# Tap matrices shipped as 32-row bands and expanded by the Pool engine, with later x loads limited to the data rows and a pre-broadcast bias

A Trainium2 kernel in raw Bass, reviewed for correctness before it was run.

## The reference

~~~python
import numpy as np
import jax
import jax.numpy as jnp
def _softmax(x, axis=-1):
    return jax.nn.softmax(x, axis=axis)
def _gelu(x):
    return jax.nn.gelu(x, approximate=True)
def _silu(x):
    return jax.nn.silu(x)
def _sigmoid(x):
    return jax.nn.sigmoid(x)
def _layernorm(x, axis=-1, eps=1e-5):
    m = jnp.mean(x, axis=axis, keepdims=True)
    v = jnp.var(x, axis=axis, keepdims=True)
    return (x - m) / jnp.sqrt(v + eps)
def _scatter_add(tgt, idx, src, axis=0):
    return tgt.at[idx].add(src)
def _segment_sum(src, seg, n):
    return jax.ops.segment_sum(src, seg, n)
kernel_name = 'mk_conv_preact_d1_conv_nchw384_624409'
def setup_inputs(seed: int = 0):
    np.random.seed(seed)
    _w = jnp.asarray
    def _rec_inputs():
        import jax
        import jax.numpy as jnp
        _gk = jax.random.key(seed)
        x = -0.0001476 + 0.9999 * jax.random.normal(jax.random.fold_in(_gk, 1), (32, 384, 56, 56), jnp.float32)
        return x
    x = _rec_inputs()
    def _L0_conv_setup():
        import jax, jax.numpy as jnp
        import numpy as np
        B, C, H, W = (32, 384, 56, 56)
        key = jax.random.key(seed)
        k1, k2, k3 = jax.random.split(key, 3)
        x = jax.random.normal(k1, (B, C, H, W), dtype=jnp.float32)
        weight = jax.random.normal(k2, (C, 1, H, 1), dtype=jnp.float32) * 0.02
        bias = jax.random.normal(k3, (C,), dtype=jnp.float32)
        return {'x': x, 'weight': weight, 'bias': bias}
    _L0_conv_all = _L0_conv_setup()
    _L0_conv_in = {k: v for k, v in _L0_conv_all.items() if k in ('weight', 'bias', )}
    del _L0_conv_all
    return {
        "x": x,
        "L0_conv_weight": _L0_conv_in["weight"],
        "L0_conv_bias": _L0_conv_in["bias"],
    }
def reference(x, L0_conv_weight, L0_conv_bias):
    import jax
    import jax.numpy as jnp
    def _L0_conv_ref(x, weight, bias):
        import jax, jax.numpy as jnp
        import numpy as np
        B, C, H, W = (32, 384, 56, 56)
        x_cat = jnp.concatenate([x, x[:, :, :-1, :]], axis=2)
        out = jax.lax.conv_general_dilated(x_cat, weight, window_strides=(1, 1), padding='VALID', dimension_numbers=('NCHW', 'OIHW', 'NCHW'), feature_group_count=x.shape[1])
        return out + bias[None, :, None, None]
    def _gn(v, G=32, eps=1e-5):
        B_, C_, H_, W_ = v.shape
        g = v.reshape(B_, G, C_ // G, H_, W_)
        m = jnp.mean(g, axis=(2, 3, 4), keepdims=True)
        s = jnp.var(g, axis=(2, 3, 4), keepdims=True)
        return ((g - m) / jnp.sqrt(s + eps)).reshape(v.shape)
    def _ln_c(v, eps=1e-6):
        m = jnp.mean(v, axis=1, keepdims=True)
        s = jnp.var(v, axis=1, keepdims=True)
        return (v - m) / jnp.sqrt(s + eps)
    def _ln_t(v, eps=1e-5):
        m = jnp.mean(v, axis=-1, keepdims=True)
        s = jnp.var(v, axis=-1, keepdims=True)
        return (v - m) / jnp.sqrt(s + eps)
    def _to_tokens(v):
        B_, C_, H_, W_ = v.shape
        return v.reshape(B_, C_, H_ * W_).transpose(0, 2, 1)
    def _from_tokens(t, like):
        B_, C_, H_, W_ = like.shape
        return t.transpose(0, 2, 1).reshape(B_, C_, H_, W_)
    x = x + _L0_conv_ref(_gn(x), L0_conv_weight, L0_conv_bias)
    return x
_drawn_inputs = setup_inputs
def setup_inputs(seed=0):
    import zlib
    import numpy as np
    out = dict(_drawn_inputs(seed))
    spreads = {}
    factors = {}
    for name, (base, spread) in spreads.items():
        noise = np.random.default_rng([zlib.crc32(name.encode()), seed]).standard_normal(out[name].shape)
        drawn = base * np.exp(spread * noise) if base else spread * noise
        out[name] = jnp.asarray(drawn.astype(out[name].dtype))
    for name, factor in factors.items():
        out[name] = (out[name] * factor).astype(out[name].dtype)
    return out
~~~

## The kernel before

This version passed the check below.

~~~python
import itertools
from contextlib import ExitStack
import concourse.bass as bass
from concourse import mybir
ALU = mybir.AluOpType
ACT = mybir.ActivationFunctionType
AXIS = mybir.AxisListType
F32 = mybir.dt.float32
B, C, H, W = 32, 384, 56, 56
GROUPS = 32
CG = C // GROUPS
EPS = 1e-5
PAR = 2
P = 128
SIDE = P // PAR
EDGE = SIDE - H
DATA = PAR * H
BP = 8
HALVES = 2
CH = CG // HALVES
ROW = CH * W
FREE = BP * ROW
N = BP * W
UNITS = GROUPS * B // (PAR * BP)
PER_GROUP = UNITS // GROUPS
COUNT = CG * H * W
SUBS = HALVES * BP * 2
BLOCK = SIDE * CG
RUN = H * CG
TAPS = PAR * BLOCK
XS = 6
NS = 2
RS = 4
BANKS = 6
KEEP = 4
LEAD_STATS = 3
LEAD_COEF = 2
LEAD_NORM = 1
DVE_CH = (0, 2, 4, 6, 8, 10)
ACT_CH = (1, 3, 5, 7, 9, 11)
def through(channels, u, c):
    return u * len(channels) + sum(k <= c for k in channels)
def build(nc, x, taps, bias, out):
    with ExitStack() as ctx:
        def sb(name, shape):
            return ctx.enter_context(nc.sbuf_tensor(name, shape, F32))
        def psum(name, shape):
            return ctx.enter_context(nc.psum_tensor(name, shape, F32))
        def sem(name):
            return ctx.enter_context(nc.semaphore(name))
        xt = sb("xt", [P, XS, HALVES, FREE])
        xn = sb("xn", [P, NS, HALVES, FREE])
        kept = sb("kept", [P, KEEP, N])
        runs = sb("runs", [P, 2, TAPS])
        bias_all = sb("bias_all", [P, C])
        neg_mean = sb("neg_mean", [P, P])
        avg = sb("avg", [P, P])
        avg_dev = sb("avg_dev", [P, P])
        eps = sb("eps", [P, 1])
        warm = sb("warm", [P, 1])
        three_halves = sb("three_halves", [P, BP])
        st = sb("st", [P, RS, HALVES, BP, 6])
        mpart = sb("mpart", [P, BP, 2])
        msum = sb("msum", [P, RS, BP])
        nmean = sb("nmean", [P, RS, BP])
        dev = sb("dev", [P, RS, SUBS])
        var = sb("var", [P, RS, BP])
        std = sb("std", [P, RS, BP])
        r0 = sb("r0", [P, RS, BP])
        hv = sb("hv", [P, BP])
        newt = sb("newt", [P, BP])
        rstd = sb("rstd", [P, RS, BP])
        shift = sb("shift", [P, RS, BP])
        conv = [psum(f"conv{p}", [P, 512]) for p in range(BANKS)]
        p_mean = psum("p_mean", [P, 512])
        p_var = psum("p_var", [P, 512])
        x_loaded = [[sem(f"x_loaded{s}_{h}") for h in range(HALVES)] for s in range(XS)]
        out_stored = [[sem(f"out_stored{s}_{h}") for h in range(HALVES)] for s in range(XS)]
        taps_loaded = [sem(f"taps_loaded{s}") for s in range(2)]
        bias_loaded = sem("bias_loaded")
        consts_set = sem("consts_set")
        runs_zeroed = sem("runs_zeroed")
        taps_laid = sem("taps_laid")
        pool_link = sem("pool_link")
        stats_ready = sem("stats_ready")
        msum_ready = sem("msum_ready")
        mean_ready = sem("mean_ready")
        nmean_ready = sem("nmean_ready")
        dev_ready = sem("dev_ready")
        pvar_ready = sem("pvar_ready")
        var_ready = sem("var_ready")
        std_ready = sem("std_ready")
        r0_ready = sem("r0_ready")
        coef_ready = sem("coef_ready")
        norm_ready = sem("norm_ready")
        conv_ready = sem("conv_ready")
        dve_taken = sem("dve_taken")
        act_evicted = sem("act_evicted")
        pool_added = sem("pool_added")
        def channel_of(tile, slot, c):
            half = tile[0:P, slot, c // CH, :].rearrange("k (b c w) -> k b c w", b=BP, c=CH)
            return half[:, :, c % CH, :]
        def bias_of(u, c):
            k = u // PER_GROUP * CG + c
            return bias_all[:, k:k + 1]
        def kept_of(u, c):
            return kept[:, (through(ACT_CH, u, c) - 1) % KEEP, :].rearrange("k (b w) -> k b w", b=BP)
        def bank(c):
            return conv[c % BANKS][:, 0:N]
        def bank_bw(c):
            return bank(c).rearrange("k (b w) -> k b w", b=BP)
        block = ctx.enter_context(nc.Block())
        @block.sync
        def _(sp):
            def load(n, h):
                if n >= UNITS:
                    return
                if n >= XS:
                    sp.wait_ge(out_stored[n % XS][h], 16 * (n // XS))
                sp.dma_start(xt[:, n % XS, h, :], x[n, :, h, :]).then_inc(x_loaded[n % XS][h], 16)
            def load_taps(g):
                sp.dma_start(runs[SIDE:P, g % 2, BLOCK:BLOCK + RUN], taps[g]).then_inc(taps_loaded[g % 2], 16)
            def store(u, h):
                last = (h + 1) * CH - 1
                sp.wait_ge(dve_taken, through(DVE_CH, u, last))
                sp.wait_ge(pool_added, through(ACT_CH, u, last))
                sp.dma_start(out[u, :, h, :], xt[EDGE:EDGE + DATA, u % XS, h, :]).then_inc(out_stored[u % XS][h], 16)
            for h in range(HALVES):
                load(0, h)
            for h in range(HALVES):
                load(1, h)
            sp.wait_ge(runs_zeroed, 1)
            load_taps(0)
            sp.dma_start(bias_all[:], bias.broadcast_to([P, C])).then_inc(bias_loaded, 16)
            for n in range(2, XS):
                for h in range(HALVES):
                    load(n, h)
                if n == 3:
                    load_taps(1)
            for u in range(UNITS):
                for h in range(HALVES):
                    store(u, h)
                    g = u // PER_GROUP + 2
                    if h == 1 and u % PER_GROUP == PER_GROUP - 1 and g < GROUPS:
                        load_taps(g)
                    if u >= 1:
                        load(u - 1 + XS, h)
            for s in range(XS):
                for h in range(HALVES):
                    sp.wait_ge(out_stored[s][h], 16 * len(range(s, UNITS, XS)))
        @block.gpsimd
        def _(pool):
            link = itertools.count(1)
            def chained(ins):
                ins.then_inc(pool_link, 1)
                pool.wait_ge(pool_link, next(link))
            chained(nc.gpsimd.memset(neg_mean[:], -1.0 / (H * SUBS // BP)))
            chained(nc.gpsimd.memset(avg[:], 1.0 / COUNT))
            chained(nc.gpsimd.memset(avg_dev[:], 1.0 / (H * SUBS // BP)))
            for m in (neg_mean, avg, avg_dev):
                chained(nc.gpsimd.memset(m[:, 0:EDGE], 0.0))
                chained(nc.gpsimd.memset(m[:, EDGE + DATA:P], 0.0))
                for first in (EDGE, SIDE):
                    cols = m[:, first:first + H]
                    chained(nc.gpsimd.affine_select(out=cols, in_=cols, compare_op=ALU.is_ge, fill=0.0,
                                                    base=-first, pattern=[[0, H]], channel_multiplier=1))
                    chained(nc.gpsimd.affine_select(out=cols, in_=cols, compare_op=ALU.is_ge, fill=0.0,
                                                    base=first + H - 1, pattern=[[0, H]], channel_multiplier=-1))
            nc.gpsimd.memset(three_halves[:], 1.5).then_inc(consts_set, 1)
            pool.wait_ge(consts_set, 2)
            def add_means(n):
                r = n % RS
                pool.wait_ge(stats_ready, n + 1)
                chained(nc.gpsimd.tensor_tensor(
                    mpart[:], st[:, r, 0, :, :].rearrange("k b (e f) -> k b e f", e=2)[:, :, :, 1],
                    st[:, r, 1, :, :].rearrange("k b (e f) -> k b e f", e=2)[:, :, :, 1], ALU.add))
                nc.gpsimd.tensor_tensor(msum[:, r, :], mpart[:, :, 0], mpart[:, :, 1], ALU.add
                                        ).then_inc(msum_ready, 1)
            def deviations(n):
                r = n % RS
                pool.wait_ge(nmean_ready, n + 1)
                d = dev[:, r, :].rearrange("k (h b e) -> k h b e", h=HALVES, b=BP)
                for h in range(HALVES):
                    means = st[:, r, h, :, :].rearrange("k b (e f) -> k b e f", e=2)[:, :, :, 1]
                    nm = nmean[:, r, :].rearrange("k (b o) -> k b o", o=1).broadcast_to([P, BP, 2])
                    ins = nc.gpsimd.tensor_tensor(d[:, h], means, nm, ALU.add)
                    ins.then_inc(pool_link, 1)
                    top = next(link)
                pool.wait_ge(pool_link, top)
                nc.gpsimd.tensor_tensor(dev[:, r, :], dev[:, r, :], dev[:, r, :], ALU.mult).then_inc(dev_ready, 1)
            def newton(n):
                r = n % RS
                pool.wait_ge(var_ready, n + 1)
                chained(nc.gpsimd.tensor_scalar(hv[:], var[:, r, :], EPS, -0.5, ALU.add, ALU.mult))
                pool.wait_ge(r0_ready, n + 1)
                chained(nc.gpsimd.tensor_tensor(newt[:], r0[:, r, :], r0[:, r, :], ALU.mult))
                chained(nc.gpsimd.tensor_tensor(newt[:], newt[:], hv[:], ALU.mult))
                chained(nc.gpsimd.tensor_tensor(newt[:], newt[:], three_halves[:], ALU.add))
                chained(nc.gpsimd.tensor_tensor(rstd[:, r, :], newt[:], r0[:, r, :], ALU.mult))
                nc.gpsimd.tensor_tensor(shift[:, r, :], nmean[:, r, :], rstd[:, r, :], ALU.mult
                                        ).then_inc(coef_ready, 1)
            def add_x(u, c):
                pool.wait_ge(act_evicted, through(ACT_CH, u, c))
                cell = channel_of(xt, u % XS, c)
                nc.gpsimd.tensor_tensor(cell, cell, kept_of(u, c), ALU.add).then_inc(pool_added, 1)
            for n in range(LEAD_COEF):
                add_means(n)
                deviations(n)
                newton(n)
            add_means(LEAD_COEF)
            for u in range(UNITS):
                n = u + LEAD_COEF
                add_x(u, ACT_CH[0])
                if n < UNITS:
                    deviations(n)
                for c in ACT_CH[1:4]:
                    add_x(u, c)
                if n < UNITS:
                    newton(n)
                add_x(u, ACT_CH[4])
                if n + 1 < UNITS:
                    add_means(n + 1)
                add_x(u, ACT_CH[5])
        @block.vector
        def _(dve):
            nc.vector.memset(eps[:], EPS).then_inc(consts_set, 1)
            nc.vector.memset(runs[:], 0.0).then_inc(runs_zeroed, 1)
            def stats(n, k0, k1):
                for k in range(k0, k1):
                    h, b = k // BP, k % BP
                    if b == 0:
                        dve.wait_ge(x_loaded[n % XS][h], 16 * (n // XS) + 16)
                    ins = nc.vector.bn_stats(st[:, n % RS, h, b, :], xt[0:P, n % XS, h, b * ROW:(b + 1) * ROW])
                if k1 == HALVES * BP:
                    ins.then_inc(stats_ready, 1)
            def lay_out(g):
                dve.wait_ge(taps_loaded[g % 2], 16 * (g // 2 + 1))
                side = runs[SIDE:P, g % 2, BLOCK:BLOCK + RUN]
                nc.vector.tensor_copy(runs[0:SIDE, g % 2, 0:RUN], side)
                nc.vector.tensor_copy(runs[0:SIDE, g % 2, RUN:BLOCK], side[:, 0:BLOCK - RUN]).then_inc(taps_laid, 1)
            def add_vars(n):
                dve.wait_ge(pvar_ready, n + 1)
                parts = p_var[:, n % RS * SUBS:(n % RS + 1) * SUBS]
                nc.vector.tensor_reduce(var[:, n % RS, :], parts.rearrange("k (h b e) -> k b h e", h=HALVES, b=BP),
                                        AXIS.XY, ALU.add).then_inc(var_ready, 1)
            def invert(n):
                dve.wait_ge(std_ready, n + 1)
                nc.vector.reciprocal(r0[:, n % RS, :], std[:, n % RS, :]).then_inc(r0_ready, 1)
            def take(u, c):
                dve.wait_ge(conv_ready, u * CG + c + 1)
                cell = channel_of(xt, u % XS, c)
                nc.vector.scalar_tensor_tensor(out=cell, in0=bank_bw(c), scalar=bias_of(u, c), in1=cell,
                                               op0=ALU.add, op1=ALU.add).then_inc(dve_taken, 1)
            ALL = HALVES * BP
            stats(0, 0, ALL)
            stats(1, 0, ALL // 2)
            add_vars(0)
            stats(1, ALL // 2, ALL * 3 // 4)
            invert(0)
            stats(1, ALL * 3 // 4, ALL)
            lay_out(0)
            stats(2, 0, ALL // 2)
            add_vars(1)
            stats(2, ALL // 2, ALL * 3 // 4)
            invert(1)
            stats(2, ALL * 3 // 4, ALL)
            dve.wait_ge(bias_loaded, 16)
            ends = (3, 6, 8, 11, 13, 16)
            for u in range(UNITS):
                for k, c in enumerate(DVE_CH):
                    if u + LEAD_STATS < UNITS:
                        stats(u + LEAD_STATS, ends[k - 1] if k else 0, ends[k])
                    take(u, c)
                    if k == 1 and u % PER_GROUP == PER_GROUP - 1 and u + 1 < UNITS:
                        lay_out((u + 1) // PER_GROUP)
                    if u + LEAD_COEF < UNITS:
                        if k == 3:
                            add_vars(u + LEAD_COEF)
                        if k == 4:
                            invert(u + LEAD_COEF)
        @block.scalar
        def _(act):
            def negmean(n):
                act.wait_ge(mean_ready, n + 1)
                nc.scalar.copy(nmean[:, n % RS, :], p_mean[:, n % RS * BP:(n % RS + 1) * BP]
                               ).then_inc(nmean_ready, 1)
            def root(n):
                act.wait_ge(var_ready, n + 1)
                nc.scalar.activation(std[:, n % RS, :], var[:, n % RS, :], ACT.Sqrt, bias=eps[:, 0:1]
                                     ).then_inc(std_ready, 1)
            def normalize(n, b0, b1):
                if b0 == 0:
                    act.wait_ge(coef_ready, n + 1)
                    if n >= NS:
                        act.wait_ge(conv_ready, (n - NS + 1) * CG)
                for b in range(b0, b1):
                    part = slice(b * ROW, (b + 1) * ROW)
                    ins = nc.scalar.activation(xn[:, n % NS, :, part], xt[0:P, n % XS, :, part], ACT.Identity,
                                               scale=rstd[:, n % RS, b:b + 1], bias=shift[:, n % RS, b:b + 1])
                if b1 == BP:
                    ins.then_inc(norm_ready, 1)
            def evict(u, c):
                act.wait_ge(conv_ready, u * CG + c + 1)
                if through(ACT_CH, u, c) > KEEP:
                    act.wait_ge(pool_added, through(ACT_CH, u, c) - KEEP)
                nc.scalar.activation(kept_of(u, c), bank_bw(c), ACT.Identity, bias=bias_of(u, c)
                                     ).then_inc(act_evicted, 1)
            act.wait_ge(consts_set, 2)
            nc.scalar.activation(warm[:], eps[:], ACT.Sqrt)
            negmean(0)
            root(0)
            negmean(1)
            normalize(0, 0, 2)
            root(1)
            normalize(0, 2, BP)
            act.wait_ge(bias_loaded, 16)
            for u in range(UNITS):
                n, m = u + LEAD_NORM, u + LEAD_COEF
                if n < UNITS:
                    normalize(n, 0, 2)
                evict(u, ACT_CH[0])
                if m < UNITS:
                    negmean(m)
                if n < UNITS:
                    normalize(n, 2, 4)
                evict(u, ACT_CH[1])
                if n < UNITS:
                    normalize(n, 4, 5)
                evict(u, ACT_CH[2])
                if n < UNITS:
                    normalize(n, 5, 7)
                evict(u, ACT_CH[3])
                if m < UNITS:
                    root(m)
                if n < UNITS:
                    normalize(n, 7, BP)
                for c in ACT_CH[4:]:
                    evict(u, c)
        @block.tensor
        def _(pe):
            def mean(n):
                pe.wait_ge(msum_ready, n + 1)
                nc.tensor.matmul(p_mean[:, n % RS * BP:(n % RS + 1) * BP], neg_mean[:], msum[:, n % RS, :],
                                 start=True, stop=True).then_inc(mean_ready, 1)
            def variance(n):
                r = n % RS
                dst = p_var[:, r * SUBS:(r + 1) * SUBS]
                squares = st[:, r].rearrange("k h b (e f) -> k (h b e) f", e=2)[:, :, 2]
                pe.wait_ge(dev_ready, n + 1)
                nc.tensor.matmul(dst, avg[:], squares, start=True, stop=False)
                nc.tensor.matmul(dst, avg_dev[:], dev[:, r, :], start=False, stop=True).then_inc(pvar_ready, 1)
            def convolve(u, c):
                if c == 0:
                    pe.wait_ge(norm_ready, u + 1)
                    if u % PER_GROUP == 0:
                        pe.wait_ge(taps_laid, u // PER_GROUP + 1)
                before = u * CG + c - BANKS
                if before >= 0:
                    v, k = before // CG, before % CG
                    if k in DVE_CH:
                        pe.wait_ge(dve_taken, through(DVE_CH, v, k))
                    else:
                        pe.wait_ge(act_evicted, through(ACT_CH, v, k))
                lay = runs[:, u // PER_GROUP % 2, :].rearrange("k (m c) -> k m c", c=CG)
                nc.tensor.matmul(bank(c), lay[:, :, c], channel_of(xn, u % NS, c), start=True, stop=True
                                 ).then_inc(conv_ready, 1)
            pe.wait_ge(consts_set, 2)
            for n in range(LEAD_COEF):
                mean(n)
                variance(n)
            for u in range(UNITS):
                n = u + LEAD_COEF
                for c in range(CG):
                    convolve(u, c)
                    if n < UNITS:
                        if c == 2:
                            mean(n)
                        if c == 5:
                            variance(n)
def kernel(x, L0_conv_weight, L0_conv_bias):
    import numpy as np
    import concourse.bacc as bacc
    from concourse.bass_utils import run_bass_kernel_spmd
    x = np.asarray(x)
    xs = x.reshape(PER_GROUP, BP, PAR, GROUPS, HALVES, CH, H, W).transpose(3, 0, 2, 6, 4, 1, 5, 7)
    xs = np.ascontiguousarray(xs).reshape(UNITS, PAR, H, HALVES, FREE)
    padded = np.zeros((UNITS, P, HALVES, FREE), np.float32)
    padded[:, EDGE:SIDE] = np.roll(xs[:, 0], -EDGE, axis=1)
    padded[:, SIDE:SIDE + H] = xs[:, 1]
    w = np.asarray(L0_conv_weight).reshape(GROUPS, CG, H)
    lag = (np.arange(SIDE)[:, None] - np.arange(H)[None, :]) % H
    ws = np.ascontiguousarray(np.take(w, lag, axis=2).transpose(0, 2, 3, 1).reshape(GROUPS, SIDE, RUN))
    bs = np.ascontiguousarray(np.asarray(L0_conv_bias).reshape(1, C))
    nc = bacc.Bacc("TRN2", target_bir_lowering=False, num_devices=1)
    arrays = {"x": padded, "taps": ws, "bias": bs}
    aps = [nc.dram_tensor(k, a.shape, F32, kind="ExternalInput").ap() for k, a in arrays.items()]
    out = nc.dram_tensor("out", (UNITS, DATA, HALVES, FREE), F32, kind="ExternalOutput").ap()
    build(nc, *aps, out)
    got = run_bass_kernel_spmd(nc, [arrays], core_ids=[0]).results[0]["out"]
    got = got.reshape(UNITS, PAR, H, HALVES, FREE)
    got = np.stack([np.roll(got[:, 0], EDGE, axis=1), got[:, 1]], axis=1)
    got = got.reshape(GROUPS, PER_GROUP, PAR, H, HALVES, BP, CH, W).transpose(1, 5, 2, 0, 4, 6, 3, 7)
    return np.ascontiguousarray(got).reshape(B, C, H, W)
~~~

## The change

The change cuts DMA traffic. The taps of four groups now arrive as one full 128-partition DMA of 32 lag rows per group, and the Pool engine rebuilds the 64-row side from them with one direct copy and one column-rotated copy. Loads after the first six units skip the 16 padding rows, which stay zero because the padding columns of the tap matrix and the padding rows of the bias are now zero. The bias arrives already replicated over the partitions.

~~~diff
--- before.py
+++ after.py
@@ -27,8 +27,13 @@
 SUBS = HALVES * BP * 2
 BLOCK = SIDE * CG
 RUN = H * CG
 TAPS = PAR * BLOCK
+SKIP = EDGE * CG
+QUAD = 32
+TURN = (H - QUAD) * CG
+PER_CHUNK = P // QUAD
+CHUNKS = GROUPS // PER_CHUNK
 XS = 6
 NS = 2
 RS = 4
 BANKS = 6
@@ -50,8 +55,9 @@
             return ctx.enter_context(nc.semaphore(name))
         xt = sb("xt", [P, XS, HALVES, FREE])
         xn = sb("xn", [P, NS, HALVES, FREE])
         kept = sb("kept", [P, KEEP, N])
+        raw = sb("raw", [P, 2, RUN])
         runs = sb("runs", [P, 2, TAPS])
         bias_all = sb("bias_all", [P, C])
         neg_mean = sb("neg_mean", [P, P])
         avg = sb("avg", [P, P])
@@ -76,8 +82,9 @@
         p_var = psum("p_var", [P, 512])
         x_loaded = [[sem(f"x_loaded{s}_{h}") for h in range(HALVES)] for s in range(XS)]
         out_stored = [[sem(f"out_stored{s}_{h}") for h in range(HALVES)] for s in range(XS)]
         taps_loaded = [sem(f"taps_loaded{s}") for s in range(2)]
+        taps_spread = sem("taps_spread")
         bias_loaded = sem("bias_loaded")
         consts_set = sem("consts_set")
         runs_zeroed = sem("runs_zeroed")
         taps_laid = sem("taps_laid")
@@ -116,11 +123,14 @@
                 if n >= UNITS:
                     return
                 if n >= XS:
                     sp.wait_ge(out_stored[n % XS][h], 16 * (n // XS))
-                sp.dma_start(xt[:, n % XS, h, :], x[n, :, h, :]).then_inc(x_loaded[n % XS][h], 16)
-            def load_taps(g):
-                sp.dma_start(runs[SIDE:P, g % 2, BLOCK:BLOCK + RUN], taps[g]).then_inc(taps_loaded[g % 2], 16)
+                rows = slice(EDGE, EDGE + DATA) if n >= XS else slice(0, P)
+                sp.dma_start(xt[rows, n % XS, h, :], x[n, rows, h, :]).then_inc(x_loaded[n % XS][h], 16)
+            def load_taps(j):
+                if j >= 2:
+                    sp.wait_ge(taps_spread, PER_CHUNK * (j - 1))
+                sp.dma_start(raw[:, j % 2, :], taps[j]).then_inc(taps_loaded[j % 2], 16)
             def store(u, h):
                 last = (h + 1) * CH - 1
                 sp.wait_ge(dve_taken, through(DVE_CH, u, last))
                 sp.wait_ge(pool_added, through(ACT_CH, u, last))
@@ -128,22 +138,20 @@
             for h in range(HALVES):
                 load(0, h)
             for h in range(HALVES):
                 load(1, h)
-            sp.wait_ge(runs_zeroed, 1)
             load_taps(0)
-            sp.dma_start(bias_all[:], bias.broadcast_to([P, C])).then_inc(bias_loaded, 16)
+            sp.dma_start(bias_all[:], bias[:, :]).then_inc(bias_loaded, 16)
             for n in range(2, XS):
                 for h in range(HALVES):
                     load(n, h)
-                if n == 3:
-                    load_taps(1)
+            load_taps(1)
             for u in range(UNITS):
                 for h in range(HALVES):
                     store(u, h)
-                    g = u // PER_GROUP + 2
-                    if h == 1 and u % PER_GROUP == PER_GROUP - 1 and g < GROUPS:
-                        load_taps(g)
+                    j = u // (PER_CHUNK * PER_GROUP) + 2
+                    if h == 1 and u % (PER_CHUNK * PER_GROUP) == (PER_CHUNK - 1) * PER_GROUP and j < CHUNKS:
+                        load_taps(j)
                     if u >= 1:
                         load(u - 1 + XS, h)
             for s in range(XS):
                 for h in range(HALVES):
@@ -198,16 +206,33 @@
                 chained(nc.gpsimd.tensor_tensor(newt[:], newt[:], three_halves[:], ALU.add))
                 chained(nc.gpsimd.tensor_tensor(rstd[:, r, :], newt[:], r0[:, r, :], ALU.mult))
                 nc.gpsimd.tensor_tensor(shift[:, r, :], nmean[:, r, :], rstd[:, r, :], ALU.mult
                                         ).then_inc(coef_ready, 1)
+            def spread(g):
+                j = g // PER_CHUNK
+                if g % PER_CHUNK == 0:
+                    pool.wait_ge(taps_loaded[j % 2], 16 * (j // 2 + 1))
+                if g >= 2:
+                    pool.wait_ge(conv_ready, (g - 1) * PER_GROUP * CG)
+                else:
+                    pool.wait_ge(runs_zeroed, 1)
+                q = g % PER_CHUNK * QUAD
+                near = runs[SIDE:SIDE + QUAD, g % 2, BLOCK:BLOCK + RUN]
+                far = runs[SIDE + QUAD:P, g % 2, BLOCK:BLOCK + RUN]
+                chained(nc.gpsimd.tensor_copy(near, raw[q:q + QUAD, j % 2, :]))
+                chained(nc.gpsimd.tensor_copy(far[:, 0:RUN - TURN], raw[q:q + QUAD, j % 2, TURN:RUN]))
+                nc.gpsimd.tensor_copy(far[:, RUN - TURN:RUN], raw[q:q + QUAD, j % 2, 0:TURN]).then_inc(taps_spread, 1)
+                pool.wait_ge(taps_spread, g + 1)
             def add_x(u, c):
                 pool.wait_ge(act_evicted, through(ACT_CH, u, c))
                 cell = channel_of(xt, u % XS, c)
                 nc.gpsimd.tensor_tensor(cell, cell, kept_of(u, c), ALU.add).then_inc(pool_added, 1)
             for n in range(LEAD_COEF):
                 add_means(n)
                 deviations(n)
                 newton(n)
+                pool.wait_ge(coef_ready, n + 1)
+                spread(n)
             add_means(LEAD_COEF)
             for u in range(UNITS):
                 n = u + LEAD_COEF
                 add_x(u, ACT_CH[0])
@@ -220,8 +245,12 @@
                 add_x(u, ACT_CH[4])
                 if n + 1 < UNITS:
                     add_means(n + 1)
                 add_x(u, ACT_CH[5])
+                g = u // PER_GROUP + 1
+                if u % PER_GROUP == 0 and 2 <= g < GROUPS:
+                    pool.wait_ge(pool_added, through(ACT_CH, u, ACT_CH[5]))
+                    spread(g)
         @block.vector
         def _(dve):
             nc.vector.memset(eps[:], EPS).then_inc(consts_set, 1)
             nc.vector.memset(runs[:], 0.0).then_inc(runs_zeroed, 1)
@@ -233,12 +262,12 @@
                     ins = nc.vector.bn_stats(st[:, n % RS, h, b, :], xt[0:P, n % XS, h, b * ROW:(b + 1) * ROW])
                 if k1 == HALVES * BP:
                     ins.then_inc(stats_ready, 1)
             def lay_out(g):
-                dve.wait_ge(taps_loaded[g % 2], 16 * (g // 2 + 1))
+                dve.wait_ge(taps_spread, g + 1)
                 side = runs[SIDE:P, g % 2, BLOCK:BLOCK + RUN]
-                nc.vector.tensor_copy(runs[0:SIDE, g % 2, 0:RUN], side)
-                nc.vector.tensor_copy(runs[0:SIDE, g % 2, RUN:BLOCK], side[:, 0:BLOCK - RUN]).then_inc(taps_laid, 1)
+                nc.vector.tensor_copy(runs[0:SIDE, g % 2, SKIP:RUN], side[:, SKIP:RUN])
+                nc.vector.tensor_copy(runs[0:SIDE, g % 2, RUN:BLOCK], side[:, 0:SKIP]).then_inc(taps_laid, 1)
             def add_vars(n):
                 dve.wait_ge(pvar_ready, n + 1)
                 parts = p_var[:, n % RS * SUBS:(n % RS + 1) * SUBS]
                 nc.vector.tensor_reduce(var[:, n % RS, :], parts.rearrange("k (h b e) -> k b h e", h=HALVES, b=BP),
@@ -387,11 +416,12 @@
     padded = np.zeros((UNITS, P, HALVES, FREE), np.float32)
     padded[:, EDGE:SIDE] = np.roll(xs[:, 0], -EDGE, axis=1)
     padded[:, SIDE:SIDE + H] = xs[:, 1]
     w = np.asarray(L0_conv_weight).reshape(GROUPS, CG, H)
-    lag = (np.arange(SIDE)[:, None] - np.arange(H)[None, :]) % H
-    ws = np.ascontiguousarray(np.take(w, lag, axis=2).transpose(0, 2, 3, 1).reshape(GROUPS, SIDE, RUN))
-    bs = np.ascontiguousarray(np.asarray(L0_conv_bias).reshape(1, C))
+    lag = (np.arange(QUAD)[:, None] - np.arange(H)[None, :]) % H
+    ws = np.ascontiguousarray(np.take(w, lag, axis=2).transpose(0, 2, 3, 1).reshape(CHUNKS, P, RUN))
+    bs = np.zeros((P, C), np.float32)
+    bs[EDGE:EDGE + DATA] = np.asarray(L0_conv_bias).reshape(1, C)
     nc = bacc.Bacc("TRN2", target_bir_lowering=False, num_devices=1)
     arrays = {"x": padded, "taps": ws, "bias": bs}
     aps = [nc.dram_tensor(k, a.shape, F32, kind="ExternalInput").ap() for k, a in arrays.items()]
     out = nc.dram_tensor("out", (UNITS, DATA, HALVES, FREE), F32, kind="ExternalOutput").ap()
~~~

## The check

The check is the build for the chip, then a run in the instruction-level simulator with its race detector on. The run must end, and the outputs must be finite and agree with the reference within bounds. The ways it can end:

A. it passes
B. a data race: two accesses to the same memory (SBUF, PSUM or DRAM) that nothing orders, a PSUM bank conflict among them
C. a semaphore race: a wait that different increments can meet, or an increment or clear that is not ordered with a wait and can change what the wait sees
D. deadlock or hang: instructions wait on each other for ever, whether the build finds the cycle, the simulator stops, or the run times out
E. NaN or inf turns up in an output or on the way
F. wrong values: finite, but they differ from the reference by more than the check allows
G. a read of memory that was never written or still holds another tile's data, or an access out of bounds
H. the build refuses the kernel: no space, an operand or instruction that the hardware rules do not allow, or a check of the builder such as low-precision accumulation
I. the chip stops the program with an error

## The review, before the run

**Tap arithmetic.** The contraction needs `w[(k-m)%56]` for k in 0..63.
- `near` (partitions 64–95, k = 0..31) is a raw copy of the band.
- `far` has k = 32 + k', so column m must be raw column (m+24) mod 56. `TURN` = 24·12 = 288. `far[:, 0:384]` takes `raw[288:672]` (columns 24..55), and `far[:, 384:672]` takes `raw[0:288]` (columns 0..23). Both are right.
- `reshape(CHUNKS, P, RUN)` puts group g at chunk g//4, rows (g%4)·32, which matches `q`.
- In `lay_out`, `SKIP` = 96 leaves columns m = 0..7 of rows 0–63 at the memset zero. Columns 56..63 come from `side[:, 0:96]`. Lengths 576 and 96 match.

**Padding rows of `xt`.** Loads with `n >= XS` no longer clear rows 0–7 and 120–127, while `take` and `add_x` still update all 128 partitions. They must add exactly zero there.
- Tap columns m < 8 and m ≥ 120 are never written after the memset, so the matmul gives 0 from finite `xn`.
- `bs` is zero in those rows.
- The averaging matrices have zero edge columns, so variance is 0 and `rstd` is about 316; `xn` stays 0·316 + 0.
- All six slots get one full load (n = 0..5).

The zeros therefore persist through all 64 units.

**Ordering of those rows.** `bn_stats` of unit n now reads bytes that Pool's `add_x` of unit n−6 wrote. The chain is `pool_added` → SP's wait in `store` → store → `out_stored` → load → `x_loaded` → DVE. It holds per half, because `last` covers that half's channels.

**`raw`.** DMA j ≥ 2 waits for `taps_spread` ≥ 4(j−1), which means groups up to 4(j−2)+3 have been spread; those are the last readers of that slot. The first two copies of `spread` are chained and the third increments `taps_spread`, so a count covers all three. Each `taps_loaded` semaphore has one DMA in flight, since DMA j is issued after Pool passed the wait for j−2.

**`runs`.** `spread(g)` for g ≥ 2 waits for `conv_ready` ≥ 24(g−1), so every matmul of group g−2 has finished with that slot. DVE's reads in `lay_out(g-2)` precede those matmuls through `taps_laid`. For g < 2 it waits for `runs_zeroed`. DVE then waits for `taps_spread` ≥ g+1 before overwriting rows 0–63, so the PE reads of group g−2 are ordered transitively.

**Counts.** `spread` runs for g = 0, 1 in the lead and for g = 2..31 at u = 2..60, so `taps_spread` goes to 32 in order. `lay_out` covers 0..31. `load_taps` covers 0, 1, and 2..7 at u = 6, 14, …, 46. Chunk j is first needed at u = 8j−2, eight units after its DMA for j ≥ 2.

**Deadlock.**
- `lay_out(0)` needs `newton(0)`, whose `var_ready` and `r0_ready` come from `add_vars(0)` and `invert(0)`, earlier in DVE order.
- For g ≥ 2, `lay_out(g)` sits at u = 2g−1 and waits for Pool to end u = 2g−2. That needs `stats`, `add_vars` and `invert` which DVE issued in unit 2g−2, and evictions that do not depend on DVE's later work.
- At u = 6, `load_taps(2)` needs `taps_spread` ≥ 4, reached at u = 4.
- Pool's self-wait on `pool_added` equals (u+1)·6, exactly the adds issued.

**PSUM.** The Pool order of `add_means`, `deviations` and `newton` is unchanged, so `mean(n+1)` still follows `negmean(n)` and `variance(n+1)` still follows `add_vars(n)`.

**Space and shapes.** SBUF grows by 5,376 bytes to about 203,000 per partition, under the roughly 208 KiB that the Trainium skill's "SBUF — State Buffer" page gives as usable. The 112-row DMA uses the partition range that the store already uses.

**Uninitialised reads.** `raw`, `bias_all` and the first `xt` loads fill all 128 partitions.

**Least trusted place.** The Pool `tensor_copy` reads partitions q..q+31 and writes 64–95 or 96–127. Every start is a multiple of 32 and each operand spans one quadrant. The "GPSIMD Engine Reference" page warns only about reading what another core has just written; `raw` is written by DMA, and Pool never reads `runs`. The waits before and after `spread` also isolate it.

Chances: A 87%, B 4%, C 1%, D 2%, E 1%, F 2%, G 1%, H 2%, I 0%.

Forecast: A

## The result

The version passed the check. It also gave the right result on a Trainium2 chip.

## Which parts matter

Each of these was run through the same check:

- the change without its part at lines 132 to 139 (from `sp.wait_ge(runs_zeroed, 1)`) of the kernel before: passed the check

## Why

The version passed the check and gave the right result on a Trainium2 chip. What follows is read from the code. The only part tested separately is the sync-engine start-up part.

**Padding rows of `xt`.** From the seventh unit on, `slice(EDGE, EDGE + DATA)` loads rows 8–119 only. Rows 0–7 and 120–127 keep what `take` and `add_x` left six units earlier. Two things make that exactly zero, and the third keeps `xn` zero there:
- `runs[0:SIDE, g % 2, SKIP:RUN]` leaves tap columns 0–7 at the memset value, and columns 120–127 are never written after it.
- `bs[EDGE:EDGE + DATA]` leaves the padding rows of the bias zero.
- The edge columns of the three averaging matrices are zero, so the shift is zero and `xn` is zero times a finite `rstd`.

All six slots get one full load first. This matters because the tap rows facing the padding are not zero in the data columns. Had the bias still filled all 128 rows, a slot's padding would hold that bias at its next use. `rstd` of about 316 would enlarge it, and the matmul would spread it into data rows: wrong values. Copying from column 0 instead of `SKIP` would let convolution output into rows 0–7 in the same way. Both slips are not run.

**Rebuilding the taps.** `far` needs its columns rotated by 24, and `TURN = (H - QUAD) * CG` is 288 elements, which is 24 columns of 12 channels. Another rotation would give finite, wrong taps for 32 rows of each side (not run).

**Reuse of `raw`.** `sp.wait_ge(taps_spread, PER_CHUNK * (j - 1))` holds DMA j until all four groups of chunk j−2 are copied out. The first two copies of `spread` are each waited for before the third, which carries the increment. The store that the sync engine issues just before this DMA already waits, through `pool_added`, for additions that Pool makes two units after the last of those spreads, so by reading of the code a smaller count would still leave the copies ahead of the DMA (not run).

**Reuse of `runs`.** Pool waits for `conv_ready` at `(g - 1) * PER_GROUP * CG`, so all 24 matmuls of group g−2 and those before them are done. Groups 0 and 1 wait for `runs_zeroed` instead. DVE's `dve.wait_ge(taps_spread, g + 1)` orders the second half of the layout behind Pool.

**Waits that could close a cycle.** For g ≥ 2, `spread(g)` ends Pool's unit 2g−2, while `lay_out(g)` stands in DVE's unit 2g−1. Everything Pool needs from DVE up to there is issued in DVE's unit 2g−2 or earlier, so the wait points backwards. The sync engine asks for `taps_spread` of 4 at u = 6, and group 3 is spread at u = 4.

**The start-up part.** With lines 132 to 139 left as before, the check still passed. In that variant the sync engine waits for `runs_zeroed`, the bias passes through `broadcast_to`, and the second tap load comes earlier. Dropping the wait is safe because taps now land in `raw`, which no memset touches, and `spread` takes the `runs_zeroed` wait itself.

The evidence does not show whether Pool's extra self-waits, such as `pool.wait_ge(coef_ready, n + 1)`, are needed. It also does not show what the change gains in time.

## On a chip

The version also gave the right result on a Trainium2 chip, so agreement there is settled for that run, though not how far timing could vary between runs. The "GPSIMD Engine Reference" page states that the eight Pool cores are not ordered against each other between consecutive instructions; by reading of the code that hazard does not arise inside `spread`, since its copies read `raw`, which a DMA wrote, and Pool never reads `runs`. Whether a chip would still give the right result without the waits inside `spread` is not run.

## The review in hindsight

The forecast was right. The step that decided it was asking what keeps the padding rows zero now that "Loads with `n >= XS` no longer clear rows 0–7 and 120–127". The review answered with tap columns, bias rows and averaging columns. It then followed the same bytes through the semaphores from `pool_added` to `x_loaded`.

The counts also held up: `taps_spread` ≥ 4(j−1) against the last reader of a `raw` slot, and, for g ≥ 2, `lay_out(g)` placed one unit after `spread(g)`. The review did not notice that the store before each such DMA already orders it behind those spreads through `pool_added`.

Another thing was left unsaid. The review showed that the padding stays zero but not why that matters to the output. The tap rows facing the padding are nonzero in the data columns, so a leak would reach stored rows although the padding itself is never stored. The review covered the removed sync-engine wait only through "For g < 2 it waits for `runs_zeroed`"; the run that kept the old start-up lines also passed and agrees with that reading.

## What to carry to other kernels

When a change stops reloading part of a buffer, list every later write to those bytes and show that each leaves the value the readers need, over every reuse of the slot. Then check that the narrower load still orders the bytes it no longer writes. When a DMA gets a new destination, a wait that guarded the old one may become unnecessary; check that the engine that now writes the old place takes that wait, and which waits the new destination needs. Here the check passed with the old start-up wait and without it.
